# A change to a kernel

A Trainium2 kernel in Tile for eight cores. Each change is traced through the code before it is run; then its result is given, and at the end why.

## The inputs

From the reference program:

~~~python
kernel_name = 'mk_early_fusion_d1_tok_img512_r4_6033d2'
~~~

The reference program's inputs, by name, type and shape, before any split over the cores:

~~~text
x: bfloat16 [64, 3, 224, 224]
txt: bfloat16 [64, 128, 128]
L0_tok_W: bfloat16 [128, 2352]
L0_tok_b: bfloat16 [128]
L0_tok_class_token: bfloat16 [1, 128]
L0_tok_pos_embed: bfloat16 [65, 128]
L0_attn_W_qkv: bfloat16 [128, 256]
L0_attn_gn_qkv_scale: bfloat16 [256]
L0_attn_gn_qkv_bias: bfloat16 [256]
L0_attn_rel_emb: bfloat16 [32, 511]
L0_attn_gn_out_scale: bfloat16 [128]
L0_attn_gn_out_bias: bfloat16 [128]
L0_ffn_Wg: bfloat16 [128, 8]
L0_ffn_W1: bfloat16 [8, 128, 512]
L0_ffn_b1: bfloat16 [8, 512]
L0_ffn_W2: bfloat16 [8, 512, 128]
L0_ffn_b2: bfloat16 [8, 128]
~~~

## The kernel

This version passes the check below. Lines that stand in the diff are not repeated here, as marked.

~~~python
import numpy as np
import ml_dtypes
from concourse import mybir, bass
AF = mybir.ActivationFunctionType
ALU = mybir.AluOpType
AX = mybir.AxisListType
F32 = mybir.dt.float32
I32 = mybir.dt.int32
BF = mybir.dt.bfloat16
L = 193
NT = 25
LI = 200
TK = 97
def input_shard_spec():
    A = ("core_a", "core_b", "hbm")
    return {"x": (A, None, None, None), "txt": (A, None, None)}
def _consts():
    p = np.arange(128)[:, None]
    n = np.arange(128)[None, :]
    ident = (p == n).astype(np.float32)
# ... lines 21 to 31 stand in the diff
    cb = np.concatenate([ident, cmat, onesm, maskq, maskz, fold.reshape(128, 256), msub], axis=1)
    g8 = (p // 8 == n // 8) / 8.0
    g4 = (p // 4 == n // 4) / 4.0
    h = (n % 64) // 8
    d = n % 8
    selq = (p == h * 16 + 8 + d).astype(np.float32)
# ... lines 38 to 44 stand in the diff
    out = outs[0]
    V, S, G, T = nc.vector, nc.scalar, nc.gpsimd, nc.tensor
    cb_np, cf_np = _consts()
    cb_d = nc.inline_tensor(cb_np, name="cbf16")
    hot_np = np.zeros((8, 8, 128), np.float32)
    hot_np[np.arange(8), np.arange(8), 0] = 1.0
    hot_d = nc.inline_tensor(hot_np.astype(ml_dtypes.bfloat16), name="hotrow")
    cf_d = nc.inline_tensor(cf_np, name="cf32")
    with tc.sbuf_pool(name="cst", bufs=1) as cst, \
         tc.sbuf_pool(name="wk", bufs=1) as wk, \
         tc.tile_pool(name="dr", bufs=1, space=bass.MemoryType.DRAM) as dr, \
         tc.psum_pool(name="pa", bufs=3) as pa, \
         tc.psum_pool(name="ph", bufs=2) as ph, \
         tc.psum_pool(name="po", bufs=1) as po:
        def atile(shape, dt=F32):
            return pa.tile(shape, dt, name="a", tag="a")
        def htile(shape, dt=F32):
            return ph.tile(shape, dt, name="h", tag="h")
        su = wk
        t0_cm = tc.sbuf_pool(name="t0", bufs=1)
        t0 = t0_cm.__enter__()
        Wn = t0.tile([128, 2352], BF, name="Wn")
# ... lines 67 to 81 stand in the diff
        hot = t0.tile([8, 8, 128], BF, name="hot")
# ... lines 83 to 97 stand in the diff
        G.dma_start(out=pr[0:1, :], in_=ins["L0_tok_class_token"][:, :])
        G.dma_start(out=pr[1:2, :], in_=ins["L0_tok_b"][:].unsqueeze(0))
        for r, nm in ((2, "L0_attn_gn_qkv_scale"), (4, "L0_attn_gn_qkv_bias")):
            v = ins[nm][:].rearrange("(o h t) -> o h t", o=1, h=8)
            dst = pr[r:r + 1, :].rearrange("o (h t) -> o h t", h=8)
            G.dma_start(out=dst[:, :, 0:8], in_=v[:, :, 8:16])
            G.dma_start(out=dst[:, :, 8:16], in_=v[:, :, 0:8])
            G.dma_start(out=pr[r + 1:r + 2, :].rearrange("o (h t) -> o h t", h=8), in_=v[:, :, 16:32])
        G.dma_start(out=pr[6:7, :], in_=ins["L0_attn_gn_out_scale"][:].unsqueeze(0))
        G.dma_start(out=pr[7:8, :], in_=ins["L0_attn_gn_out_bias"][:].unsqueeze(0))
        G.dma_start(out=pr[8:16, :], in_=ins["L0_ffn_b2"][:, :])
# ... lines 109 to 122 stand in the diff
        onesm = cb[:, o:o + 128]; o += 128
        maskq = cb[:, o:o + 16]; o += 16
        maskz = cb[:, o:o + 32]; o += 32
# ... lines 126 to 133 stand in the diff
        G.memset(onec[:], 1.0)
        S.preload_act_table_set("natural_log_exp_and_others")
        eps5 = cst.tile([128, 1], F32, name="eps5")
# ... lines 137 to 145 stand in the diff
        VP1 = [cst.tile([65, 2, 8, 32], BF, name=f"VP1{p}") for p in range(2)]
        for k in range(1):
            V.memset(LREL[k][:].rearrange("p a b -> p (a b)").bitcast(F32), 0.0)
# ... lines 149 to 154 stand in the diff
        wV = cst.tile([128, 8, 16], BF, name="wV")
        wQ = cst.tile([128, 8, 8], BF, name="wQ")
        wK = cst.tile([128, 8, 8], BF, name="wK")
        G.tensor_copy(wA[:, :, 0:8], wn[:, :, 8:16])
        G.tensor_copy(wA[:, :, 8:16], wn[:, :, 0:8])
        G.tensor_copy(wV[:], wn[:, :, 16:32])
        G.tensor_copy(wQ[:], wn[:, :, 0:8])
        G.tensor_copy(wK[:], wn[:, :, 8:16])
        scr = [dr.tile([2, 128, L], BF, name=f"scr{p}") for p in range(4)]
        PT = cst.tile([128, 16], F32, name="PT")
        posT = cst.tile([128, 65], F32, name="posT")
        ps = atile([128, 1024], BF)
        T.transpose(ps[:, 0:16], pr[:], ident[0:16, 0:16])
        T.transpose(ps[:, 16:81], pos[:], ident[0:65, 0:65])
        V.tensor_copy(PT[:], ps[:, 0:16])
        V.tensor_copy(posT[:], ps[:, 16:81])
        gos, gob = PT[:, 6:7], PT[:, 7:8]
        b2c = cst.tile([128, 1], F32, name="b2c")
        V.tensor_reduce(out=b2c[:], in_=PT[:, 8:16], axis=AX.X, op=ALU.add)
        V.tensor_scalar(out=b2c[:], in0=b2c[:], scalar1=2.0, scalar2=None, op0=ALU.mult)
        WT = su.tile([84, 28, 128], BF, name="WT")
        Wv = Wn[:].rearrange("h (q j) -> h q j", j=28)
        for k in range(2):
            wp = htile([128, 2, 1024], BF)
            for j in range(14):
                T.transpose(wp[0:84, j // 7, 128 * (j % 7):128 * (j % 7) + 128], Wv[:, :, 14 * k + j], ident)
            for q in range(2):
                eng = V.tensor_copy if q == 0 else S.copy
                eng(WT[:, 14 * k + 7 * q:14 * k + 7 * q + 7, :],
# ... lines 184 to 191 stand in the diff
            S.copy(h[:, :, 65:L], tp[:, 0:256].rearrange("p (b t) -> p b t", b=2))
            pt = atile([128, 2, 64])
            xv = xt[p % 2][:].rearrange("q b y (w j) -> q (b y) w j", j=28)
            for j in range(28):
                T.matmul(pt[:].rearrange("h b (y w) -> h (b y) w", w=8), lhsT=WT[:, j, :], rhs=xv[:, :, :, j],
                         start=(j == 0), stop=(j == 27))
            V.scalar_tensor_tensor(out=h[:, :, 1:65], in0=pt[:], scalar=PT[:, 1:2],
                                   in1=posT[:, 1:65].unsqueeze(1).to_broadcast([128, 2, 64]),
                                   op0=ALU.add, op1=ALU.mult)
            V.tensor_tensor(out=h[:, :, 0:1], in0=PT[:, 0:1].unsqueeze(1).to_broadcast([128, 2, 1]),
                            in1=posT[:, 0:1].unsqueeze(1).to_broadcast([128, 2, 1]), op=ALU.mult)
            yield
            hc = atile([128, 2, L])
            T.matmul(hc[:], lhsT=cmat, rhs=h[:, :, 0:L], start=True, stop=True)
            sq = su.tile([128, 2, L], BF, name="sq", tag="sq", bufs=1)
            S.activation(sq[:], hc[:], AF.Square)
            va = atile([128, 2, L])
            T.matmul(va[:], lhsT=onesm, rhs=sq[:], start=True, stop=True)
# ... lines 210 to 218 stand in the diff
            qk = atile([128, 2, L])
            for b in range(2):
                T.matmul(qk[64 * b:64 * b + 64, 0], lhsT=wQ[:].rearrange("c h e -> c (h e)"), rhs=xl[:, b, :], start=True, stop=True)
            for b in range(2):
                T.matmul(qk[64 * b:64 * b + 64, 1], lhsT=wK[:].rearrange("c h e -> c (h e)"), rhs=xl[:, b, ::-1], start=True, stop=True)
            st = wk.tile([128, 4, 6], F32, name="st", tag="st", bufs=2)
            mv = wk.tile([128, 4, 3], F32, name="mv", tag="mv", bufs=2)
            for k in range(4):
                V.bn_stats(out=st[:, k], in_=av[:, k // 2, L * (k % 2):L * (k % 2) + L])
            for k in range(4):
                V.bn_aggr(out=mv[:, k, 0:2], in_=st[:, k])
            V.tensor_tensor(out=mv[:, :, 2], in0=mv[:, :, 0], in1=mv[:, :, 0], op=ALU.mult)
            gp = atile([128, 64])
            T.matmul(gp[:, 0:12], lhsT=g8, rhs=mv[:].rearrange("p a b -> p (a b)"), start=True, stop=True)
            gs = wk.tile([128, 4, 3], F32, name="gs", tag="gs", bufs=2)
            V.tensor_copy(gs[:].rearrange("p a b -> p (a b)"), gp[:, 0:12])
            vg = wk.tile([128, 4], F32, name="vg", tag="vg", bufs=2)
            m2 = wk.tile([128, 4], F32, name="m2", tag="m2", bufs=2)
            V.tensor_tensor(out=m2[:], in0=gs[:, :, 0], in1=gs[:, :, 0], op=ALU.mult)
            V.tensor_tensor(out=vg[:], in0=gs[:, :, 1], in1=gs[:, :, 2], op=ALU.add)
            V.scalar_tensor_tensor(out=vg[:], in0=vg[:], scalar=1e-4, in1=m2[:], op0=ALU.add, op1=ALU.subtract)
            rsqrt(vg[:], 128, 4)
            ac = wk.tile([128, 4, 2], F32, name="ac", tag="ac", bufs=2)
            V.tensor_tensor(out=ac[:, :, 0].rearrange("p (k b) -> p k b", k=2), in0=vg[:].rearrange("p (k b) -> p k b", k=2),
                            in1=PT[:, 2:4].unsqueeze(2).to_broadcast([128, 2, 2]), op=ALU.mult)
            V.tensor_tensor(out=m2[:], in0=gs[:, :, 0], in1=ac[:, :, 0], op=ALU.mult)
            V.tensor_tensor(out=ac[:, :, 1].rearrange("p (k b) -> p k b", k=2),
                            in0=PT[:, 4:6].unsqueeze(2).to_broadcast([128, 2, 2]),
                            in1=m2[:].rearrange("p (k b) -> p k b", k=2), op=ALU.subtract)
            gq = atile([128, 64])
            T.matmul(gq[:, 0:4], lhsT=selq, rhs=ac[:, 0:2].rearrange("p a b -> p (a b)"), start=True, stop=True)
            T.matmul(gq[:, 4:8], lhsT=selk, rhs=ac[:, 0:2].rearrange("p a b -> p (a b)"), start=True, stop=True)
            aq = wk.tile([128, 2, 2], F32, name="aq", tag="aq", bufs=2)
            gqv = gq[:, 0:8].rearrange("p (q b c) -> p q b c", q=2, b=2)
            V.tensor_copy(aq[0:64], gqv[0:64, :, 0])
            V.tensor_copy(aq[64:128], gqv[64:128, :, 1])
            yield
            qn = su.tile([128, 2, L], BF, name="qn", tag="qn", bufs=2)
            for b in range(2):
                V.tensor_scalar(out=qn[:, b], in0=av[:, 0, L * b:L * b + L], scalar1=ac[:, b, 0:1], scalar2=ac[:, b, 1:2],
                                op0=ALU.mult, op1=ALU.add)
            nc.sync.dma_start(out=scr[p][:].rearrange("b c t -> c b t"), in_=qn[:])
            S.activation(QQ[p % 2][:], qk[:, 0], AF.Identity, bias=aq[:, 0, 1:2], scale=aq[:, 0, 0:1])
            V.tensor_scalar(out=KR[p % 2][:], in0=qk[:, 1], scalar1=aq[:, 1, 0:1], scalar2=aq[:, 1, 1:2], op0=ALU.mult, op1=ALU.add)
            vn = su.tile([128, 2, L], BF, name="vn", tag="vn", bufs=2)
            for b in range(2):
                S.activation(vn[:, b], av[:, 1, L * b:L * b + L], AF.Identity, bias=ac[:, 2 + b, 1:2], scale=ac[:, 2 + b, 0:1])
            vp = atile([128, 4, 128], BF)
            for b in range(2):
                T.transpose(vp[:, b], vn[:, b, 0:128], ident)
                T.transpose(vp[0:65, 2 + b], vn[:, b, 128:L], ident)
            for b in range(2):
                for (dst, src) in ((VP0[p % 2], vp[:, b]), (VP1[p % 2], vp[0:65, 2 + b])):
                    for hh in range(2):
                        V.tensor_copy(dst[:, b].rearrange("p (g k) m -> p g k m", k=2)[:, :, hh, 16 * hh:16 * hh + 16],
                                      src.rearrange("p (g k d) -> p g k d", k=2, d=16)[:, :, hh])
            yield
        def fill(p):
            for s in range(8):
# ... lines 278 to 288 stand in the diff
            for g in range(13):
                n = min(2, NT - 2 * g)
                ps = atile([128, 2, L])
                for k in range(n):
                    a = 2 * g + k
                    T.matmul(ps[:, k], lhsT=lrel[:, :, a], rhs=RX[:, a:a + L], start=True, stop=False)
                    T.matmul(ps[:, k], lhsT=lqk[:, :, a], rhs=KR[p % 2][:], start=False, stop=True)
                mx = wk.tile([128, 2], F32, name="mx", tag="mx", bufs=3)
                V.tensor_reduce(out=mx[:, 0:n], in_=ps[:, 0:n], axis=AX.X, op=ALU.max)
                V.tensor_tensor(out=LS[:, 2 * g:2 * g + n], in0=ps[:, 0:n],
# ... lines 299 to 312 stand in the diff
                for k in range(n):
                    T.transpose(ep[:, k], E[:, 4 * q + k, 0:128], ident)
# ... lines 315 to 349 stand in the diff
            for b in range(2):
                av = atile([128, 256])
                avv = av[:, 0:LI].rearrange("p (s a) -> p a s", a=NT)
                for kc in range(2):
                    for hh in range(2):
                        for g in range(4):
                            h = 2 * g + hh
                            lhsT, src = (VP0[p % 2][:, b, h], ET0) if kc == 0 else (VP1[p % 2][:, b, h], ET1)
                            T.matmul(avv[32 * g:32 * g + 32], lhsT=lhsT, rhs=src[:, :, 8 * (b * 8 + h):8 * (b * 8 + h) + 8],
                                     start=(kc == 0 and hh == 0), stop=True,
                                     skip_group_check=True, tile_position=(0, 32 * g))
                for hh in range(2):
                    for q in range(4):
                        for g in range(4):
                            bh = b * 8 + 2 * g + hh
                            T.matmul(avv[32 * g:32 * g + 32, :, 2 * q:2 * q + 2], lhsT=fold[:, q, hh],
                                     rhs=Z[:, :, 2 * bh:2 * bh + 2], start=False, stop=True,
                                     skip_group_check=True, tile_position=(0, 32 * g))
                V.tensor_tensor(out=O[:, b], in0=av[:, 0:LI], in1=RB[:, b], op=ALU.mult)
                V.bn_stats(out=st[:, b], in_=O[:, b, 0:L])
# ... lines 370 to 375 stand in the diff
            V.tensor_copy(gs[:].rearrange("p a b -> p (a b)"), gp[:, 0:6])
            vg = wk.tile([128, 2], F32, name="vg2", tag="vg2", bufs=2)
            m2 = wk.tile([128, 2], F32, name="m22", tag="m22", bufs=2)
            V.tensor_tensor(out=m2[:], in0=gs[:, :, 0], in1=gs[:, :, 0], op=ALU.mult)
            V.tensor_tensor(out=vg[:], in0=gs[:, :, 1], in1=gs[:, :, 2], op=ALU.add)
            V.scalar_tensor_tensor(out=vg[:], in0=vg[:], scalar=1e-4, in1=m2[:], op0=ALU.add, op1=ALU.subtract)
            rsqrt(vg[:], 128, 2)
            av_ = wk.tile([128, 2], F32, name="ga", tag="ga", bufs=2)
            cv_ = wk.tile([128, 2], F32, name="gc", tag="gc", bufs=2)
            V.tensor_scalar(out=av_[:], in0=vg[:], scalar1=gos, scalar2=None, op0=ALU.mult)
            V.tensor_tensor(out=m2[:], in0=gs[:, :, 0], in1=av_[:], op=ALU.mult)
            V.tensor_scalar(out=cv_[:], in0=m2[:], scalar1=-1.0, scalar2=gob, op0=ALU.mult, op1=ALU.add)
            yield
# ... lines 389 to 397 stand in the diff
                for k in range(2):
                    T.transpose(tp[0:TK, 2 * b + k], h2[:, b, k::2], ident)
                    T.matmul(lg[0:TK, 8 * (2 * b + k):8 * (2 * b + k) + 8], lhsT=h2[:, b, k::2], rhs=wgc[:], start=True, stop=True)
            st4 = wk.tile([128, 4, 6], F32, name="st4", tag="st4", bufs=2)
            mv4 = wk.tile([128, 4, 2], F32, name="mv4", tag="mv4", bufs=2)
            t8 = wk.tile([128, 4, 8], F32, name="t8", tag="t8", bufs=2)
            for k in range(4):
                V.bn_stats(out=st4[0:TK, k], in_=tp[0:TK, k])
            for k in range(4):
                V.bn_aggr(out=mv4[0:TK, k], in_=st4[0:TK, k])
            for k in range(4):
                V.max(out=t8[0:TK, k], in_=lg[0:TK, 8 * k:8 * k + 8])
            vv = wk.tile([128, 4], F32, name="vv", tag="vv", bufs=2)
            V.tensor_scalar(out=vv[0:TK], in0=mv4[0:TK, :, 1], scalar1=1e-5, scalar2=None, op0=ALU.add)
            rsqrt(vv[0:TK], TK, 4)
            dl = wk.tile([128, 4], F32, name="dl", tag="dl", bufs=2)
            V.tensor_tensor(out=dl[0:TK], in0=t8[0:TK, :, 0], in1=t8[0:TK, :, 1], op=ALU.subtract)
            V.tensor_tensor(out=dl[0:TK], in0=dl[0:TK], in1=vv[0:TK, 0:4], op=ALU.mult)
            th = wk.tile([128, 4], F32, name="th", tag="th", bufs=2)
            S.activation(th[0:TK], dl[0:TK], AF.Tanh, scale=0.5)
            rp = wk.tile([128, 2, 4], F32, name="rp", tag="rp", bufs=2)
            for i, sg in ((0, 0.5), (1, -0.5)):
                V.tensor_scalar(out=rp[0:TK, i], in0=th[0:TK], scalar1=sg, scalar2=0.5, op0=ALU.mult, op1=ALU.add)
            V.tensor_tensor(out=rp[0:TK], in0=rp[0:TK], in1=vv[0:TK, 0:4].unsqueeze(1).to_broadcast([TK, 2, 4]), op=ALU.mult)
            wi = wk.tile([128, 2, 4, 128], BF, name="wi", tag="wi", bufs=1)
            V.memset(wi[0:TK, :, :, 0:1], 1.0)
            for i in range(2):
# ... lines 425 to 430 stand in the diff
                    T.transpose(wtp[:, 4 * i + k, 0:TK], wi[0:TK, i, k], ident[0:TK, 0:TK])
            V.tensor_copy(wt[:].rearrange("p i (k t) -> p (i k) t", k=4), wtp[:, :, 0:TK])
            yield
        W1p = cst.tile([128, 8, 512], BF, name="W1p")
        wgc = cst.tile([128, 8], BF, name="wgc")
        def prep_ffn():
            for e in range(8):
                ps = atile([128, 512])
                T.matmul(ps[:], lhsT=msub, rhs=W1[:, e], start=True, stop=False)
                T.matmul(ps[:], lhsT=hot[:, e], rhs=b1[:], start=False, stop=True)
                S.copy(W1p[:, e], ps[:])
                yield
        NC4 = 4 * TK
        def ffn(p, wt, h2, snd):
            acc = po.tile([128, NC4], F32, name="acc", tag="o")
            pend = []
            def mm2():
                ft, srcs = pend.pop(0)
                for k, src in enumerate(srcs):
                    T.matmul(acc[:], lhsT=W2[:, ft], rhs=src, start=(ft == 0 and k == 0),
                             stop=(ft == 31 and k == len(srcs) - 1))
            for ft in range(32):
                hp = htile([128, 2, 512])
                for i in range(2):
                    T.matmul(hp[:, i, 0:NC4], lhsT=W1p[:, ft // 4, 128 * (ft % 4):128 * (ft % 4) + 128], rhs=wt[:, i], start=True, stop=True)
                if len(pend) > 2:
                    mm2()
                hb = ff.tile([128, 2, NC4], BF, name="hb", tag="hb", bufs=5)
                S.activation(hb[:], hp[:, :, 0:NC4], AF.Gelu)
                hs = ff.tile([128, NC4], BF, name="hs", tag="hs", bufs=5)
                G.tensor_tensor(out=hs[:], in0=hb[:, 0], in1=hb[:, 1], op=ALU.add)
                pend.append((ft, (hs[:],)))
                yield
            while pend:
                mm2()
            oT = ff.tile([128, 2, 2, TK], BF, name="oT", tag="oT", bufs=2)
            V.scalar_tensor_tensor(out=oT[:].rearrange("p b k t -> p (b k) t"), in0=acc[:].rearrange("p (k t) -> p k t", k=4), scalar=b2c[:],
                                   in1=h2p(h2),
                                   op0=ALU.add, op1=ALU.add)
            op = atile([128, 4, 128], BF)
            for k in range(4):
                T.transpose(op[0:TK, k], oT[:, k // 2, k % 2], ident)
            V.tensor_copy(snd[:], op[0:TK].rearrange("p k c -> p (k c)"))
            yield
        hperm = {}
        def h2p(h2):
            return hperm[id(h2)][:]
        def store(p, snd, rcv):
            with tc.collective(replica_groups=[list(range(8))], shared_outs=[rcv[:]], sems=1) as cc:
                (sem,) = cc.sems
                inc = cc.remote_dma_broadcast_einops(rcv[:], snd[:], remote_sem=sem, repeat="R p f -> S p R f")
                cc.wait_inc(sem, inc, acquire=[rcv[:]])
            ov = out[:].rearrange("(r q) t c -> q t r c", q=8)
            for b in range(2):
                src = rcv[:, :, 256 * b:256 * b + 256]
                dst = ov[2 * p + b]
                nc.sync.dma_start(out=dst[0:192].rearrange("(t k) r c -> t r k c", k=2).rearrange("t r k c -> t r (k c)"), in_=src[0:96])
                nc.sync.dma_start(out=dst[192:193], in_=src[96:97, :, 0:128])
        def run(*gens):
            gens = [iter(g) for g in gens]
            while gens:
                for g in list(gens):
                    try:
                        next(g)
                    except StopIteration:
                        gens.remove(g)
        def mix(main, side, ratio):
            acc = 0.0
            side_live = True
            for _ in main:
                acc += ratio
                while acc >= 1.0 and side_live:
                    acc -= 1.0
                    try:
                        next(side)
                    except StopIteration:
                        side_live = False
        h2s = [cst.tile([128, 2, 194], BF, name=f"h2_{p}") for p in range(3)]
        hps = [cst.tile([128, 4, TK], BF, name=f"hp_{p}") for p in range(3)]
# ... lines 510 to 556 stand in the diff
~~~

## The check

Each version is built for the chip and then run in the instruction-level simulator with its race detector on. The run must end, and the outputs must be finite and agree with the reference within bounds. A version can fail by a data race, a semaphore race, a deadlock, NaN or inf, wrong values, a read of memory that it has not written, or a refusal by the build. The simulator fills memory that was never written with NaN and refuses most reads of bytes that still belong to an earlier tile. Tile gives a tile its slot at its first write; tiles of one tag take their slots in the order in which the code first writes them, while other ready work may be reordered; a deadlock over slots is found when the kernel is built. The race detector takes semaphore waits and drains, with what follows from them, as order. Queue order serves between TensorE's matmuls and transposes, except in the row-tile case below; on another engine it does not order a compute instruction's write after an earlier compute instruction's read, whatever the distance. It also counts as data races, when nothing orders them, two engines on one PSUM bank and 32-partition quadrant, reads included; two matmuls from different row tiles of one tiling mode into one bank and quadrant; and two Pool instructions in which different Q7 cores both read or both write the same 16 partitions, the cores being counted from each operand's start partition. A wait on an engine's compute instruction covers its earlier compute instructions. Most reads of SBUF or PSUM bytes last written under another tensor's name are refused, padding included.

## Change 1, to the kernel above

~~~diff
--- before.py
+++ after.py
@@ -21,11 +21,11 @@
     cmat = ident - 1.0 / 128
     onesm = np.full((128, 128), 1.0 / 128, np.float32)
     maskq = (np.arange(16)[None, :] == p // 8).astype(np.float32)
-    maskz = ((p % 2) == (np.arange(32)[None, :] % 2)).astype(np.float32)
+    maskz = (((p % 32) // 16) == (np.arange(32)[None, :] % 2)).astype(np.float32)
     fold = np.zeros((128, 4, 2, 32), np.float32)
     r = np.arange(128)
     for hh in range(2):
-        fold[r, r // 32, hh, hh * 16 + (r % 32) // 2] = 1.0
+        fold[r, r // 32, hh, hh * 16 + r % 16] = 1.0
     msub = ident.copy()
     msub[0, :] = -1.0
     msub[:, 0] = 0.0
@@ -38,7 +38,8 @@
     selk = (p == h * 16 + d).astype(np.float32)
     selb = [(p // 8 == b * 8 + n // 16).astype(np.float32) for b in range(2)]
     masks = (np.arange(8)[None, :] == p % 8).astype(np.float32)
-    cf = np.concatenate([g8, g4, selq, selk] + selb + [masks], axis=1).astype(np.float32)
+    cf = np.concatenate([g8, g4, selq, selk], axis=1).astype(np.float32)
+    cb = np.concatenate([cb] + selb + [masks], axis=1)
     return cb.astype(ml_dtypes.bfloat16), cf
 def kernel(tc, ins, outs):
     nc = tc.nc
@@ -67,15 +68,15 @@
         xt = [su.tile([84, 2, 8, 224], BF, name=f"xt{p}") for p in range(2)]
         txt = su.tile([128, 8, 128], BF, name="txt")
         cb = cst.tile([128, cb_np.shape[1]], BF, name="cb")
-        cf = cst.tile([128, 776], F32, name="cf")
+        cf = cst.tile([128, 512], F32, name="cf")
         wn = cst.tile([128, 8, 32], BF, name="wn")
         pos = cst.tile([65, 128], BF, name="pos")
         pr = cst.tile([16, 128], BF, name="pr")
         RX = cst.tile([128, 217], BF, name="RX")
         RVa = t0.tile([128, 16, LI], BF, name="RVa")
         RVb = t0.tile([65, 16, LI], BF, name="RVb")
-        RV0 = cst.tile([128, 4, 16, 50], BF, name="RV0")
-        RV1 = cst.tile([65, 4, 16, 50], BF, name="RV1")
+        RV0 = cst.tile([128, 4, NT, 32], BF, name="RV0")
+        RV1 = cst.tile([65, 4, NT, 32], BF, name="RV1")
         W1 = t0.tile([128, 8, 512], BF, name="W1")
         W2 = cst.tile([128, 32, 128], BF, name="W2")
         b1 = t0.tile([8, 512], BF, name="b1")
@@ -83,15 +84,15 @@
         wg = cst.tile([128, 8], BF, name="wg")
         rel = ins["L0_attn_rel_emb"]
         nc.sync.dma_start(out=Wn[:], in_=ins["L0_tok_W"][:, :])
-        def load_x(p, eng):
+        def load_x(p, engs):
             for b in range(2):
                 for c in range(3):
-                    eng.dma_start(out=xt[p % 2][28 * c:28 * c + 28, b],
-                                  in_=ins["x"][2 * p + b, c].rearrange("(y i) w -> i y w", i=28))
+                    engs[b].dma_start(out=xt[p % 2][28 * c:28 * c + 28, b],
+                                      in_=ins["x"][2 * p + b, c].rearrange("(y i) w -> i y w", i=28))
         S.dma_start(out=cb[:], in_=cb_d[:, :])
-        load_x(0, nc.sync)
+        load_x(0, (nc.sync, S))
         S.dma_start(out=pos[:], in_=ins["L0_tok_pos_embed"][:, :])
-        S.dma_start(out=txt[:, 0:2], in_=ins["txt"][0:2].rearrange("b t c -> t b c"))
+        S.dma_start(out=txt[:], in_=ins["txt"][:].rearrange("b t c -> t b c"))
         S.dma_start(out=wn[:], in_=ins["L0_attn_W_qkv"][:].rearrange("c (h t) -> c h t", h=8))
         S.dma_start(out=cf[:], in_=cf_d[:, :])
         G.dma_start(out=wg[:], in_=ins["L0_ffn_Wg"][:, :])
@@ -109,14 +110,16 @@
         for s in range(8):
             S.dma_start(out=RX[16 * s:16 * s + 16, :],
                         in_=bass.AP(tensor=rel, offset=25 * s, ap=[[511, 16], [1, 217]]))
-        load_x(1, nc.sync)
-        nc.sync.dma_start(out=txt[:, 2:8], in_=ins["txt"][2:8].rearrange("b t c -> t b c"))
-        nc.sync.dma_start(out=RVa[:], in_=bass.AP(tensor=rel, offset=16 * 511, ap=[[1, 128], [511, 16], [1, LI]]))
-        nc.sync.dma_start(out=RVb[:], in_=bass.AP(tensor=rel, offset=16 * 511 + 128, ap=[[1, 65], [511, 16], [1, LI]]))
-        nc.sync.dma_start(out=W1[:], in_=ins["L0_ffn_W1"][:].rearrange("e d f -> d e f"))
-        nc.sync.dma_start(out=b1[:], in_=ins["L0_ffn_b1"][:, :])
-        nc.sync.dma_start(out=hot[:], in_=hot_d[:, :, :])
-        nc.sync.dma_start(out=W2[:], in_=ins["L0_ffn_W2"][:].rearrange("e (k f) d -> f (e k) d", f=128))
+        load_x(1, (nc.sync, nc.sync))
+        def loads_b():
+            nc.sync.dma_start(out=RVa[:], in_=bass.AP(tensor=rel, offset=16 * 511, ap=[[1, 128], [511, 16], [1, LI]]))
+            nc.sync.dma_start(out=RVb[:], in_=bass.AP(tensor=rel, offset=16 * 511 + 128, ap=[[1, 65], [511, 16], [1, LI]]))
+            nc.sync.dma_start(out=W1[:], in_=ins["L0_ffn_W1"][:].rearrange("e d f -> d e f"))
+            nc.sync.dma_start(out=b1[:], in_=ins["L0_ffn_b1"][:, :])
+            nc.sync.dma_start(out=hot[:], in_=hot_d[:, :, :])
+            load_x(2, (nc.sync, nc.sync))
+            nc.sync.dma_start(out=W2[:], in_=ins["L0_ffn_W2"][:].rearrange("e (k f) d -> f (e k) d", f=128))
+            load_x(3, (nc.sync, nc.sync))
         o = 0
         ident = cb[:, o:o + 128]; o += 128
         cmat = cb[:, o:o + 128]; o += 128
@@ -126,8 +129,8 @@
         fold = cb[:, o:o + 256].rearrange("p (q k m) -> p q k m", q=4, k=2); o += 256
         msub = cb[:, o:o + 128]; o += 128
         g8, g4, selq, selk = (cf[:, 128 * k:128 * k + 128] for k in range(4))
-        selb = [cf[:, 512:640], cf[:, 640:768]]
-        masks = cf[:, 768:776]
+        selb = [cb[:, o:o + 128], cb[:, o + 128:o + 256]]
+        masks = cb[:, o + 256:o + 264]
         nhalf = cst.tile([128, 4], F32, name="nhalf")
         G.memset(nhalf[:], -0.5)
         onec = cst.tile([128, 1], BF, name="onec")
@@ -137,9 +140,11 @@
         eps4 = cst.tile([128, 1], F32, name="eps4")
         G.memset(eps5[:], 1e-5)
         G.memset(eps4[:], 1e-4)
-        hT = [cst.tile([128, 2, 194], BF, name=f"hT{p}") for p in range(2)]
+        hT = [cst.tile([128, 2, 194], BF, name=f"hT{p}") for p in range(4)]
+        XL = [cst.tile([128, 2, L], BF, name=f"XL{p}") for p in range(4)]
         LREL = [cst.tile([128, 16, LI], BF, name=f"LREL{k}") for k in range(1)]
         LQK = [cst.tile([128, 16, LI], BF, name=f"LQK{p}") for p in range(1)]
+        maskqf = cst.tile([128, 16, L], BF, name="maskqf")
         QQ = [cst.tile([128, L], BF, name=f"QQ{p}") for p in range(2)]
         KR = [cst.tile([128, L], BF, name=f"KR{p}") for p in range(2)]
         VP0 = [cst.tile([128, 2, 8, 32], BF, name=f"VP0{p}") for p in range(2)]
@@ -149,6 +154,7 @@
         for p in range(2):
             G.memset(VP0[p][:], 0.0)
             G.memset(VP1[p][:], 0.0)
+        for p in range(4):
             G.memset(hT[p][:, :, L:194], 0.0)
         G.memset(LQK[0][:, :, L:LI], 0.0)
         wA = cst.tile([128, 8, 16], BF, name="wA")
@@ -184,8 +190,8 @@
                     wp[0:84, q, 0:896].rearrange("p (j h) -> p j h", j=7))
         def rsqrt(v, np_, n):
             G.tensor_tensor(out=v, in0=v, in1=nhalf[0:np_, 0:n], op=ALU.pow)
-        def prep(p):
-            h = hT[p % 2]
+        def prep_a(p):
+            h = hT[p]
             tp = atile([128, 1024], BF)
             for b in range(2):
                 T.transpose(tp[:, 128 * b:128 * b + 128], txt[:, 2 * p + b, :], ident)
@@ -210,9 +216,11 @@
             rs = su.tile([128, 2, L], F32, name="rs", tag="rs", bufs=1)
             S.activation(rs[:], va[:], AF.Ln, bias=eps5[:])
             S.activation(rs[:], rs[:], AF.Exp, scale=-0.5)
-            xl = su.tile([128, 2, L], BF, name="xl", tag="xl", bufs=2)
+            xl = XL[p]
             V.tensor_tensor(out=xl[:], in0=hc[:], in1=rs[:], op=ALU.mult)
             yield
+        def prep_b(p):
+            xl = XL[p]
             av = htile([128, 2, 512])
             T.matmul(av[:, 0, 0:386].rearrange("p (b t) -> p b t", b=2), lhsT=wA[:].rearrange("c h e -> c (h e)"), rhs=xl[:], start=True, stop=True)
             T.matmul(av[:, 1, 0:386].rearrange("p (b t) -> p b t", b=2), lhsT=wV[:].rearrange("c h e -> c (h e)"), rhs=xl[:, :, ::-1], start=True, stop=True)
@@ -278,11 +286,15 @@
                 ni = min(25, L - 25 * s)
                 nc.sync.dma_start(out=LREL[0][16 * s:16 * s + 16, :, 25 * s:25 * s + ni],
                                   in_=scr[p][:, :, 25 * s:25 * s + ni].rearrange("b (h e) t -> e (b h) t", e=16))
-            G.tensor_tensor(out=LQK[0][:, :, 0:L], in0=QQ[p % 2][:].unsqueeze(1).to_broadcast([128, 16, L]),
-                            in1=maskq.unsqueeze(2).to_broadcast([128, 16, L]), op=ALU.mult)
-        for dst, src in ((RV0, RVa), (RV1, RVb)):
-            for q in range(4):
-                G.tensor_copy(dst[:, q], src[:, :, 50 * q:50 * q + 50])
+            V.tensor_tensor(out=LQK[0][:, :, 0:L], in0=QQ[p % 2][:].unsqueeze(1).to_broadcast([128, 16, L]), in1=maskqf[:], op=ALU.mult)
+        G.tensor_copy(maskqf[:], maskq.unsqueeze(2).to_broadcast([128, 16, L]))
+        def relayout():
+            for dst, src in ((RV0, RVa), (RV1, RVb)):
+                for q in range(4):
+                    for k in range(2):
+                        G.tensor_copy(dst[:, q, :, 16 * k:16 * k + 16],
+                                      src[:, :, 50 * q + 25 * k:50 * q + 25 * k + 25].rearrange("j d a -> j a d"))
+                    yield
         def attn_logits(p, LS):
             lrel = LREL[0][:].rearrange("p n i -> p (n i)").rearrange("p (n a) -> p n a", a=NT)
             lqk = LQK[0][:].rearrange("p n i -> p (n i)").rearrange("p (n a) -> p n a", a=NT)
@@ -299,14 +311,25 @@
                                 in1=mx[:, 0:n].unsqueeze(2).to_broadcast([128, n, L]), op=ALU.subtract)
                 yield
         def attn_exp(LS, E):
-            S.activation(E[:].rearrange("p a j -> p (a j)"), LS[:].rearrange("p a j -> p (a j)"), AF.Exp)
-        rv0 = [RV0[:, q].rearrange("p d u -> p (d u)").rearrange("p (n a) -> p n a", a=NT) for q in range(4)]
-        rv1 = [RV1[:, q].rearrange("p d u -> p (d u)").rearrange("p (n a) -> p n a", a=NT) for q in range(4)]
+            for lo, hi in ((0, 13), (13, NT)):
+                S.activation(E[:, lo:hi].rearrange("p a j -> p (a j)"), LS[:, lo:hi].rearrange("p a j -> p (a j)"), AF.Exp)
         def attn_out(p, E, h2, wt):
             ET0 = wk.tile([128, NT, 128], BF, name="ET0", tag="ET0")
             ET1 = wk.tile([65, NT, 128], BF, name="ET1", tag="ET1")
             Z = wk.tile([128, NT, 32], BF, name="Z", tag="Z")
             RB = wk.tile([128, 2, LI], F32, name="RB", tag="RB")
+            def wve(q):
+                n = min(4, NT - 4 * q)
+                wp = atile([128, 4, 32])
+                for a in range(4 * q, 4 * q + n):
+                    for rv, et in ((RV0, ET0), (RV1, ET1)):
+                        mv_ = et[:, a].rearrange("p (n s) -> p n s", s=8)
+                        for g in range(4):
+                            T.matmul(wp[32 * g:32 * g + 32, a - 4 * q].rearrange("p (n k) -> p n k", k=2), lhsT=rv[:, g, a],
+                                     rhs=mv_[:, :, 2 * g:2 * g + 2], start=(et is ET0), stop=True,
+                                     skip_group_check=True, tile_position=(0, 32 * g))
+                V.tensor_tensor(out=Z[:, 4 * q:4 * q + n], in0=wp[:, 0:n],
+                                in1=maskz.unsqueeze(1).to_broadcast([128, n, 32]), op=ALU.mult)
             for q in range(7):
                 n = min(4, NT - 4 * q)
                 ep = atile([128, 8, 128], BF)
@@ -315,35 +338,28 @@
                     T.transpose(ep[0:65, 4 + k], E[:, 4 * q + k, 128:L], ident)
                 V.tensor_copy(ET0[:, 4 * q:4 * q + n], ep[:, 0:n])
                 V.tensor_copy(ET1[:, 4 * q:4 * q + n], ep[0:65, 4:4 + n])
+                if q >= 2:
+                    wve(q - 2)
                 yield
-                if q not in (3, 6):
-                    continue
-                a0, n = (0, 16) if q == 3 else (16, NT - 16)
-                wp = atile([128, 16, 32])
-                for a in range(a0, a0 + n):
-                    for rv, et in ((rv0, ET0), (rv1, ET1)):
-                        mv_ = et[:, a].rearrange("p (n s) -> p n s", s=8)
-                        for g in range(4):
-                            T.matmul(wp[32 * g:32 * g + 32, a - a0].rearrange("p (n k) -> p n k", k=2), lhsT=rv[g][:, :, a],
-                                     rhs=mv_[:, :, 2 * g:2 * g + 2], start=(et is ET0), stop=True,
-                                     skip_group_check=True, tile_position=(0, 32 * g))
-                V.tensor_tensor(out=Z[:, a0:a0 + n], in0=wp[:, 0:n],
-                                in1=maskz.unsqueeze(1).to_broadcast([128, n, 32]), op=ALU.mult)
-                yield
+            wve(5)
+            yield
+            wve(6)
+            yield
             sm = atile([128, 2, 256])
             for a in range(NT):
                 T.matmul(sm[:, 0, a:a + 1], lhsT=ET0[:, a], rhs=onec[:], start=True, stop=False)
                 T.matmul(sm[:, 0, a:a + 1], lhsT=ET1[:, a], rhs=onec[0:65], start=False, stop=True)
             rr = wk.tile([128, NT], F32, name="rr", tag="rr", bufs=2)
             V.reciprocal(out=rr[:], in_=sm[:, 0, 0:NT])
-            rm = wk.tile([128, 8, NT], F32, name="rm", tag="rm", bufs=1)
+            rm = wk.tile([128, 8, NT], BF, name="rm", tag="rm", bufs=1)
             G.tensor_tensor(out=rm[:], in0=rr[:].unsqueeze(1).to_broadcast([128, 8, NT]),
                             in1=masks.unsqueeze(2).to_broadcast([128, 8, NT]), op=ALU.mult)
+            yield
             rb = atile([128, 2, 256])
             for b in range(2):
                 T.matmul(rb[:, b, 0:LI], lhsT=selb[b], rhs=rm[:].rearrange("p s a -> p (s a)"), start=True, stop=True)
             S.copy(RB[:], rb[:, :, 0:LI])
-            yield
+            yield 'av'
             st = wk.tile([128, 2, 6], F32, name="st2", tag="st2", bufs=2)
             mv = wk.tile([128, 2, 3], F32, name="mv2", tag="mv2", bufs=2)
             O = wk.tile([128, 2, LI], F32, name="O", tag="O", bufs=1)
@@ -370,6 +386,7 @@
                 V.bn_aggr(out=mv[:, b, 0:2], in_=st[:, b])
                 yield
             V.tensor_tensor(out=mv[:, :, 2], in0=mv[:, :, 0], in1=mv[:, :, 0], op=ALU.mult)
+            yield 'gap'
             gp = atile([128, 64])
             T.matmul(gp[:, 0:6], lhsT=g4, rhs=mv[:].rearrange("p a b -> p (a b)"), start=True, stop=True)
             gs = wk.tile([128, 2, 3], F32, name="gs2", tag="gs2", bufs=2)
@@ -389,9 +406,10 @@
             tmp = wk.tile([128, 2, L], F32, name="tmp", tag="tmp", bufs=1)
             for b in range(2):
                 V.tensor_scalar(out=tmp[:, b], in0=O[:, b, 0:L], scalar1=av_[:, b:b + 1], scalar2=cv_[:, b:b + 1], op0=ALU.mult, op1=ALU.add)
-            V.tensor_tensor(out=h2[:, :, 0:L], in0=tmp[:], in1=hT[p % 2][:, :, 0:L], op=ALU.add)
+            V.tensor_tensor(out=h2[:, :, 0:L], in0=tmp[:], in1=hT[p][:, :, 0:L], op=ALU.add)
             V.memset(h2[:, :, L:194], 0.0)
-            yield
+            for _ in range(4):
+                yield 'gap'
             tp = atile([128, 4, 128], BF)
             lg = atile([128, 64])
             for b in range(2):
@@ -425,6 +443,8 @@
                 for k in range(4):
                     V.tensor_scalar(out=wi[0:TK, i, k, 1:128], in0=tp[0:TK, k, 1:128], scalar1=mv4[0:TK, k, 0:1],
                                     scalar2=rp[0:TK, i, k:k + 1], op0=ALU.subtract, op1=ALU.mult)
+            for _ in range(4):
+                yield 'gap'
             wtp = atile([128, 8, TK + 1], BF)
             for i in range(2):
                 for k in range(4):
@@ -510,47 +530,67 @@
         wts = [cst.tile([128, 2, NC4], BF, name=f"wt_{p}") for p in range(3)]
         for k in range(3):
             hperm[id(h2s[k])] = hps[k]
-        def attn(p):
-            LS = wk.tile([128, NT, L], F32, name="LS", tag="LS")
-            E = wk.tile([128, NT, L], BF, name="E", tag="E")
-            yield from attn_logits(p, LS)
-            attn_exp(LS, E)
-            yield
-            if p:
-                if p < 3:
-                    load_x(p + 1, nc.sync)
-                    yield from prep(p + 1)
-                    fill(p + 1)
-                    yield
-            yield from attn_out(p, E, h2s[p % 3], wts[p % 3])
+        Ls, Es = {}, {}
+        def logits(p):
+            Ls[p] = wk.tile([128, NT, L], F32, name="LS", tag="LS")
+            yield from attn_logits(p, Ls[p])
+        def expo(p):
+            Es[p] = wk.tile([128, NT, L], BF, name="E", tag="E")
+            attn_exp(Ls[p], Es[p])
+            yield
+        def rest(p):
+            yield from attn_out(p, Es[p], h2s[p % 3], wts[p % 3])
             h2 = h2s[p % 3]
             for b in range(2):
                 G.tensor_copy(hps[p % 3][:, 2 * b:2 * b + 2, :], h2[:, b].rearrange("p (t k) -> p k t", k=2))
             done.add(p)
             yield
+        def seq(*gens):
+            for g in gens:
+                yield from g
+        def filler(p):
+            fill(p)
+            yield
+        def alt(g, k):
+            for x in g:
+                yield x
+                if x == 'av':
+                    break
+            live = [g, k]
+            while live:
+                for y in list(live):
+                    try:
+                        yield next(y)
+                    except StopIteration:
+                        live.remove(y)
         done = set()
         ps = atile([128, 64])
         T.matmul(ps[:, 0:8], lhsT=cmat, rhs=wg[:], start=True, stop=True)
         V.tensor_copy(wgc[:], ps[:, 0:8])
-        run(prep(0))
+        run(prep_a(0))
+        run(prep_b(0))
         fill(0)
-        run(attn(0))
-        run(prep_ffn())
+        loads_b()
+        run(seq(logits(0), expo(0)), seq(prep_a(1), prep_a(2), prep_a(3)))
+        run(rest(0), seq(relayout(), prep_ffn(), prep_b(1), filler(1)))
         t0_cm.__exit__(None, None, None)
         ff_cm = tc.sbuf_pool(name="ff", bufs=1, reuse_waits="tile")
         ff = ff_cm.__enter__()
         def chain():
-            yield from prep(1)
-            fill(1)
-            yield
+            yield from logits(1)
             for p in range(1, 4):
-                yield from attn(p)
+                yield from expo(p)
+                if p < 3:
+                    yield from prep_b(p + 1)
+                    fill(p + 1)
+                    yield
+                yield from (alt(rest(p), logits(p + 1)) if p < 3 else rest(p))
         side = chain()
         for p in range(4):
             while p not in done:
                 next(side)
             snd = ff.tile([TK, 512], BF, name="snd", tag="snd", bufs=2)
-            mix(ffn(p, wts[p % 3], h2s[p % 3], snd), side, 1.5)
+            mix(ffn(p, wts[p % 3], h2s[p % 3], snd), side, (1.4, 1.4, 1.2, 1)[p])
             rcv = ff.tile([TK, 8, 512], BF, name="rcv", tag="rcv", bufs=2)
             store(p, snd, rcv)
         ff_cm.__exit__(None, None, None)
~~~

### Trace

1. The hunks, in order.
- `maskz` and `fold` change from interleaved (2d+k) to blocked (16k+d) rows. `selb` and `masks` move from `cf` (776 to 512 columns, F32) to `cb` (BF).
- `RV0`, `RV1` become `[128|65, 4, NT, 32]`.
- `load_x` takes two queues; `txt` comes in one load; `RVa`, `RVb`, `W1`, `b1`, `hot`, `W2` and the `x` loads for p = 2, 3 move into `loads_b()`.
- There are four `hT`, four `XL` and a new `maskqf`; `prep` splits into `prep_a` and `prep_b`.
- `fill` forms `LQK` on VectorE; the `RV0`/`RV1` copies move into the generator `relayout()`.
- `attn_exp` is split in two; `wve(q)` handles up to four `a` in a `[128, 4, 32]` PSUM tile of tag `a`; `rm` is BF; yields are added.
- The top-level schedule is rebuilt with `seq`, `alt`, `rest`, `logits`, `expo`.

2. Does the blocked row order agree everywhere? `relayout` puts `src[j, d, 50*q + 25*k + a]` at `dst[j, q, a, 16*k + d]`, so `lhsT=rv[:, g, a]` gives PSUM partition 32g + 16k + d. `maskz` keeps `(p % 32) // 16` equal to the column's k, and `fold` sends r to `hh * 16 + r % 16`, which is d. For r = 53: g = 1, k = 1, d = 5; `fold` column is 5 or 21. The old form sent 2d+k through `(r % 32) // 2` to the same d, so the permutation is consistent.

3. Do the constants line up? `cb` now ends in two 128-column `selb` blocks and 8 `masks` columns. After `msub`, `o` stands at their start, and `cb[:, o:o+128]`, `cb[:, o+128:o+256]`, `cb[:, o+256:o+264]` match. `cf` has 4 × 128 = 512 columns, which matches its tile. The `rb` matmul now has BF on both sides; zeros and ones are exact in BF.

4. Is the PSUM accumulation in `wve` sound? For each `a`, four `start=True` matmuls go to four quadrants (column tiles), then four `start=False` matmuls to the same columns. The Trainium skill's PSUM page says that a first matmul clears bits, not data, over its bank and quadrants. The next `a` clears the bits of finished columns only, and its own second matmul finds its bits set. All these tiles share one row tile, so no row-tile clash arises. Largest trip n = 4: 4 × 32 × 4 = 512 bytes, inside one bank. Last trip, q = 6: n = 1.

5. Who writes `RV0` and `RV1` before `wve` reads them? In the earlier version eight `G.tensor_copy` calls stood at top level, before any attention. Now they are in `relayout()`, first entered by `run(rest(0), seq(relayout(), prep_ffn(), prep_b(1), filler(1)))`. `run` takes one `next` from each generator in list order, and `rest(0)` is first.
- Round 1: `rest(0)` does q = 0 of `attn_out`, with no `wve`, and yields. `relayout` writes `RV0[:, 0]` and yields.
- Round 2: `rest(0)` does q = 1 and yields. `relayout` writes `RV0[:, 1]` and yields.
- Round 3: `rest(0)` does q = 2, and `if q >= 2: wve(q - 2)` calls `wve(0)` before its yield.

`wve(0)` loops `for rv, et in ((RV0, ET0), (RV1, ET1))` and `for g in range(4)`, reading `rv[:, g, a]` for a = 0..3. At that point only `RV0[:, 0]` and `RV0[:, 1]` have been written.

6. Could another line have written the rest? `RV0[:, 2]`, `RV0[:, 3]` and all of `RV1` are written only in `relayout`'s later trips: `RV0[:, 2]` in round 3 after `wve(0)`, `RV0[:, 3]` in round 4, and `RV1[:, 0..3]` in rounds 5 to 8. The printed lines show no memset of them, and the tiles carry no initial data. Tile takes dependencies from the order in which instructions are written, so the later copy becomes a write after a read and cannot supply the earlier read. `RV1` does not even have its first write, hence no slot of its own, when the TensorE instruction names it. By round 7, `wve(4)` still reads `RV1[:, 2]` and `RV1[:, 3]` ahead of their copies. This is a certain read of unwritten bytes.

7. Are the moved `x` loads in order? `xt` still has two tiles and `prep_a(p)` reads `xt[p % 2]`. The sequence is `load_x(0)`, `load_x(1)`, `prep_a(0)`, `prep_b(0)`, `fill(0)`, `loads_b()`, then `prep_a(1)`. Inside `loads_b()`, `load_x(2)` overwrites `xt[0]`, whose reader `prep_a(0)` is already written; that is a properly ordered reuse. `load_x(3)` overwrites `xt[1]` before `prep_a(1)` is written. So `prep_a(1)` reads images 6 and 7 instead of 2 and 3: finite but wrong values, a second fault.

8. Do the new holds on tag `a` (three slots) close a cycle? `prep_b` holds `qk` across its yield, which leaves two slots. `tp` and `lg` in `rest` are both live with no yield between their first write and last read. `ep` is copied out before `wp` is written. With `logits`' single `ps`, every release comes from work written before the next need, so no cycle shows.

9. Are `LS` and `E` safe? `expo(p)` consumes `LS` before `logits(p + 1)` writes it again, and `expo(p + 1)` follows the end of `alt(rest(p), logits(p + 1))`. `XL[p]` and `hT[p]` now have one buffer per p, so neither is overwritten. `maskqf` is written on GpSimd at top level ahead of `fill(0)`, so `LQK` reads valid bytes.

10. Ranking: the `wve(0)` matmuls of the first attention block would name unwritten `RV0` quarters and a wholly unwritten `RV1`, on every schedule. The swapped images would show only when outputs are compared. NaN could follow from the same bytes, but the unwritten read itself comes first. The forecast is a failure by a read of memory never written.

Verdict before the run: it reads memory that it has not written, or goes out of bounds (chance of passing: 2 in 100).

### Result

The version read memory that it had not written, or went out of bounds.

~~~text
concourse.bass_interp.WorkerFailure: Worker process crashed during simulation: 1 (exit code 1), 2 (exit code 1), 3 (exit code 1), 4 (exit code 1), 5 (exit code 1), 6 (exit code 1), 7 (exit code 1), 8 (exit code 1)
Worker 1 raised RuntimeError: Attempt to read data for sbuf tensor RV0_126 (id: 18) accessed memory that's uninitialized
(The other workers' errors are in this exception's `raised`, and on stderr.)
~~~

## Trying a fix

Steps 5 and 6 found this: the message's RV0_126 is tile `RV0`, whose later quarters `wve(0)` reads uncopied; all eight workers fail alike. The whole of `relayout()` must precede `rest(0)`. Step 7's early `load_x(3)` is cured too, by placing it after `prep_a(1)`.

~~~diff
--- before.py
+++ after.py
@@ -120,5 +120,4 @@
             load_x(2, (nc.sync, nc.sync))
             nc.sync.dma_start(out=W2[:], in_=ins["L0_ffn_W2"][:].rearrange("e (k f) d -> f (e k) d", f=128))
-            load_x(3, (nc.sync, nc.sync))
         o = 0
         ident = cb[:, o:o + 128]; o += 128
@@ -549,4 +548,7 @@
             for g in gens:
                 yield from g
+        def late_x(p):
+            load_x(p, (nc.sync, nc.sync))
+            yield
         def filler(p):
             fill(p)
@@ -572,6 +574,6 @@
         fill(0)
         loads_b()
-        run(seq(logits(0), expo(0)), seq(prep_a(1), prep_a(2), prep_a(3)))
-        run(rest(0), seq(relayout(), prep_ffn(), prep_b(1), filler(1)))
+        run(seq(logits(0), expo(0)), seq(prep_a(1), late_x(3), prep_a(2), prep_a(3)), relayout())
+        run(rest(0), seq(prep_ffn(), prep_b(1), filler(1)))
         t0_cm.__exit__(None, None, None)
         ff_cm = tc.sbuf_pool(name="ff", bufs=1, reuse_waits="tile")
~~~

The first `run` ends only when all eight copies are written, so every `wve` read of `RV0` and `RV1` follows its write. `load_x(3)` now follows the matmuls of `prep_a(1)` and precedes those of `prep_a(3)`. No tile is added. The remaining risks are the BF rounding of `rm` and a hidden ordering fault, since the earlier run stopped before outputs were compared. Chance of passing: 85 in 100.

The patched version passed the check.

The run confirms that the patched version passes, outputs included; it was not run on a chip. It cures the unwritten read. It gives up interleaving `relayout()` with `rest(0)`; the move of `load_x(3)` was not tested alone. Only Worker 1's error text is shown, so "fail alike" is unproven. "must precede `rest(0)`" is too strong: preceding `wve(0)` suffices. "all eight copies" are eight quarters, written by 16 `G.tensor_copy` calls.

## Why change 1 failed

The deciding rule is the check's refusal of never-written bytes. Tile takes dependencies from trace order, so a copy written after its reader becomes a write after a read and supplies nothing. Before the change the eight copies stood at top level, ahead of every attention generator, so no order of rounds could put a reader first.

A chip would meet the fault too, though none was run: the code issues those matmuls ahead of the copies, so `Z` for the first pair would be formed in part from whatever the SBUF held.

The trace in hindsight. Step 5 decided it, by playing `run` round by round, and step 6 rightly placed the remaining copies. The message bears this out for `RV0`; `RV1` was not reached.

Step 7's second fault stood in the code, but the first run stopped before any output was compared. No run shows it alone: the patched version lacks both faults. Step 10's "swapped images" is wrong: images 6 and 7 would be used twice, and images 2 and 3 never. The failing version was built and reached the simulator, and a deadlock over slots is found at the build, so step 8's finding of no cycle holds.

To carry over. When a top-level write moves into a generator interleaved with its reader, play the rounds in list order and check for each call of the reader that every slice it indexes, not just the first slice, has been written by then.
